# A change to a kernel

A Trainium2 kernel in raw Bass. Each change is traced through the code before it is run; then its result is given, and at the end why.

## The inputs

From the reference program:

~~~python
kernel_name = 'mk_adaln_ffn_d1_seqx_r8_fed4b7'
~~~

The reference program's inputs, by name, type and shape:

~~~text
x: float32 [32, 32, 512]
itok_B_2_6: int32 [32]
L0_cond_W_gate: float32 [1376, 512]
L0_cond_W_up: float32 [1376, 512]
L0_cond_W_down: float32 [512, 1376]
L0_cond_A_gate: float32 [1, 16, 16, 512]
L0_cond_B_gate: float32 [1, 16, 1376, 16]
L0_cond_A_up: float32 [1, 16, 16, 512]
L0_cond_B_up: float32 [1, 16, 1376, 16]
L0_cond_A_down: float32 [1, 16, 16, 1376]
L0_cond_B_down: float32 [1, 16, 512, 16]
L0_ffn_router_weight: float32 [64, 512]
L0_ffn_router_bias: float32 [64]
L0_ffn_expert_bias: float32 [64, 512]
~~~

## The kernel

This version passes the check below. Parts that the changes do not touch are left out, as marked.

~~~python
from contextlib import ExitStack
import concourse.bass as bass
from concourse import mybir
F32 = mybir.dt.float32
F32R = mybir.dt.float32r
I32 = mybir.dt.int32
ALU = mybir.AluOpType
ACT = mybir.ActivationFunctionType
AX_X = mybir.AxisListType.X
P = 128
SEQ = 32
RANK = 16
ADAPTERS = 16
H = 512
F = 1376
E = 64
BATCH = 32
TOKENS = BATCH * SEQ
HC = H // P
FC = -(-F // P)
ROWS = P // RANK
GT = ROWS * SEQ
BT = 512
BLOCKS = TOKENS // BT
assert BLOCKS == 2
GB = BT // GT
BB = BT // SEQ
GROUPS = BLOCKS * GB
TC = BT // P
MATS = 2
GU = MATS * P
A_GU = MATS * HC * RANK
# ... lines 33 to 41 stand in the diff
        self.blk = blk
        self.known = first if pair is None else None
        self.j = first + run
        self.n = blk * FC + first + run
        self.slot = (blk * FC + first) % 2
        self.fills = (blk * FC + first) // 2 + 1 + (0 if pair is None else pair)
        self.first, self.pair = first, pair
    def shift(self, by):
        if self.known is not None and self.known + by >= FC:
            return Step(self.blk + 1, self.known + by - FC)
# ... lines 52 to 58 stand in the diff
        body(Step(blk, head, pair))
        body(Step(blk, head + 1, pair))
    for j in range(FC - tail, FC):
        body(Step(blk, j))
T_ORDER = [(0, 0), (0, 1)]
for _b in range(BLOCKS):
    T_ORDER += [(_b + 1, 0), (_b, 2), (_b + 1, 1)] if _b + 1 < BLOCKS else [(_b, 2)]
def t_count(blk, m):
    return T_ORDER.index((blk, m)) + 1
def build(nc, x_t, adapter, adapter_rows, lane, masks, w_in, a_tab, b_tab, b_down_tab, router_t, router_bias,
          expert_bias, out_t):
    ctx = ExitStack()
    with ctx:
        def sb(name, shape, dt=F32):
            return ctx.enter_context(nc.sbuf_tensor(name, shape, dt))
        def bank(name):
            return ctx.enter_context(nc.psum_tensor(name, [P, 512], F32))
        def sem(name):
            return ctx.enter_context(nc.semaphore(name))
        x_raw = sb("x_raw", [P, HC, BT])
        w_raw = [sb(f"w_raw{s}", [P, HC * GU + H]) for s in range(2)]
        b_raw = [sb(f"b_raw{s}", [P, GB, GU]) for s in range(2)]
        bd_raw = sb("bd_raw", [P, GB, H])
        a_raw = sb("a_raw", [P, BATCH, A_ROW])
        x_s = [[sb(f"x_{k}{b}", [P, HC, BT], F32R) for k in ("hi", "lo")] for b in range(BLOCKS)]
        w_s = [[sb(f"w_{k}{s}", [P, HC * GU + H], F32R) for k in ("hi", "lo")] for s in range(2)]
        b_s = [[sb(f"b_{k}{s}", [P, GB, GU], F32R) for k in ("hi", "lo")] for s in range(2)]
        ad_s = [[sb(f"ad_{k}{s}", [P, BB * RANK], F32R) for k in ("hi", "lo")] for s in range(2)]
        bd_s = [sb(f"bd_{k}", [P, GB, H], F32R) for k in ("hi", "lo")]
        agu_s = [sb(f"agu_{k}", [P, MATS * HC, BB * RANK], F32R) for k in ("hi", "lo")]
        t_s = [[sb(f"t{m}_{k}", [P, BT], F32R) for k in ("hi", "lo")] for m in range(3)]
        act_s = [[sb(f"act_{k}{s}", [P, BT], F32R) for k in ("hi", "lo")] for s in range(2)]
        t_f = sb("t_f", [P, BT])
        silu = sb("silu", [P, BT])
        act_f = sb("act_f", [P, BT])
        down = sb("down", [P, HC, BT])
# ... lines 95 to 114 stand in the diff
        idx_base = sb("idx_base", [P, GROUPS], I32)
        two_chunks = sb("two_chunks", [P, GB], I32)
        idx = [sb(f"idx{s}", [P, GB], I32) for s in range(2)]
        gate_ps = bank("gate_ps")
        up_ps = bank("up_ps")
# ... lines 120 to 127 stand in the diff
        a_loaded = [sem(f"a_loaded{b}") for b in range(BLOCKS)]
        adapter_loaded = sem("adapter_loaded")
        rows_loaded = sem("rows_loaded")
        mask_loaded = sem("mask_loaded")
        small_loaded = sem("small_loaded")
# ... lines 133 to 136 left out
        ones_ready = sem("ones_ready")
        x_hi = sem("x_hi")
        x_lo = sem("x_lo")
        agu_hi = sem("agu_hi")
        agu_lo = sem("agu_lo")
        gu_hi = sem("gu_hi")
        gu_lo = sem("gu_lo")
# ... lines 144 to 146 left out
        bd_lo = sem("bd_lo")
        t_masked = sem("t_masked")
        t_hi = sem("t_hi")
        t_lo = sem("t_lo")
        t_done = sem("t_done")
# ... lines 152 to 157 stand in the diff
        act_lo = sem("act_lo")
        block_done = sem("block_done")
        down_v = sem("down_v")
        down_a = sem("down_a")
        logits_done = sem("logits_done")
        router_step = sem("router_step")
# ... lines 164 to 170 stand in the diff
        scaled_p = sem("scaled_p")
        added_v = sem("added_v")
        added_p = sem("added_p")
        mix_done = sem("mix_done")
        mixed = sem("mixed")
        stored = sem("stored")
        def raw(tile):
            return tile.bitcast(F32)
        block = ctx.enter_context(nc.Block())
# ... lines 180 to 230 stand in the diff
            pool.wait_ge(step_ready, 1)
            pool.wait_ge(idx_ready, 2)
            def gather_b(st):
                if st.reuses():
                    pool.wait_ge(gu_lo, st.n - 1)
                at = idx[st.slot]
                if st.known is not None and st.known < 2:
                    nc.gpsimd.tensor_scalar(at[:, :], idx_base[:, st.blk * GB:(st.blk + 1) * GB], st.known * ADAPTERS * RANK,
                                            None, ALU.add).then_inc(idx_step, 1)
                else:
                    nc.gpsimd.tensor_tensor(at[:, :], at[:, :], two_chunks[:, :], ALU.add).then_inc(idx_step, 1)
                pool.wait_ge(idx_step, st.n + 1)
                pool.sem_inc(idx_taken, 1)
# ... lines 244 to 289 stand in the diff
                act_copy(w_s[s][0][:, 0:HC * GU], w_raw[s][:, 0:HC * GU])
                act.wait_ge(b_loaded[s], 16 * GB * st.fills)
# ... lines 292 to 297 stand in the diff
                act_copy(ad_s[s][0][:, :].rearrange("p (b r) -> p b r", r=RANK), a_down_of(st.blk, st.j)).then_inc(d_hi, 1)
            def t_head(blk, m):
                act.wait_ge(t_masked, t_count(blk, m))
                act_copy(t_s[m][0][:, :], t_f[:, :]).then_inc(t_hi, 1)
# ... lines 302 to 370 stand in the diff
                dve.wait_ge(d_hi, st.n + 1)
                sub(w_s[s][1][:, HC * GU:], w_raw[s][:, HC * GU:], w_s[s][0][:, HC * GU:])
                view = [t[:, :].rearrange("p (b r) -> p b r", r=RANK) for t in ad_s[s]]
                sub(view[1], a_down_of(st.blk, st.j), view[0]).then_inc(d_lo, 1)
            def t_split(src, blk, m):
                if t_count(blk, m) > 1:
                    dve.wait_ge(t_lo, t_count(blk, m) - 1)
                for g in range(GB):
                    cols = slice(g * GT, (g + 1) * GT)
                    last = nc.vector.tensor_tensor(t_f[:, cols], src[:, cols], block_diag, ALU.mult)
# ... lines 381 to 431 stand in the diff
            dve.wait_ge(t_done, 1)
# ... lines 433 to 480 stand in the diff
                pe.matmul(out, w[0], x[0], start=start, stop=False, skip_group_check=True)
                pe.matmul(out, w[0], x[1], start=False, stop=False, skip_group_check=True)
                return pe.matmul(out, w[1], x[0], start=False, stop=stop, skip_group_check=True)
            def both(pair, *at):
                return [t[at] for t in pair]
# ... lines 486 to 496 stand in the diff
                        last = three(aux_ps[:, g * GT:(g + 1) * GT],
                                     both(agu_s, ALLP, m * HC + c, slice(g * P, (g + 1) * P)),
# ... lines 499 to 524 stand in the diff
                pe.wait_ge(act_lo, st.n + 1)
                first = st.known == 0
# ... lines 527 to 539 stand in the diff
                pe.wait_ge(t_lo, t_count(blk, 2))
                for h in range(HC):
                    for g in range(GB):
# ... lines 543 to 588 stand in the diff
                down_step(Step(blk, FC - 1))
# ... lines 590 to 600 stand in the diff
    from concourse import mybir as mb
    from concourse.bass_utils import run_bass_kernel_spmd
    pre = "L0_cond_"
    get = {k: np.ascontiguousarray(v) for k, v in inputs.items()}
    pad = FC * P
# ... lines 606 to 609 left out
    x_t = get["x"].reshape(TOKENS, H).T.reshape(HC, P, TOKENS).transpose(1, 0, 2)
# ... lines 611 to 613 left out
    w_in = np.concatenate([gu, wd], axis=2)
# ... lines 615 to 618 left out
    a_tab = np.concatenate([a_gu, a_down], axis=2)
    b_gu = np.stack([hidden_major(get[pre + k][0].transpose(0, 2, 1), pad).reshape(ADAPTERS * RANK, FC, P)
                     for k in ("B_gate", "B_up")], axis=2)
    b_tab = b_gu.transpose(1, 0, 2, 3).reshape(FC * ADAPTERS * RANK, GU)
    b_down = get[pre + "B_down"][0].transpose(0, 2, 1).reshape(ADAPTERS * RANK, H)
    adapter = get["itok_B_2_6"].reshape(1, BATCH)
    adapter_rows = np.repeat(adapter[0], RANK).reshape(GROUPS, P).T
    lane = (np.arange(P) % RANK).astype(np.int32).reshape(P, 1)
# ... lines 627 to 633 stand in the diff
    arrays = {k: np.ascontiguousarray(v) for k, v in arrays.items()}
    nc = bacc.Bacc("TRN2", target_bir_lowering=False, num_devices=1)
    args = {k: nc.dram_tensor(k, v.shape, mb.dt.from_np(v.dtype), kind="ExternalInput").ap() for k, v in arrays.items()}
    out = nc.dram_tensor("out_t", (P, HC, TOKENS), mb.dt.float32, kind="ExternalOutput").ap()
    build(nc, out_t=out, **args)
    got = run_bass_kernel_spmd(nc, [arrays], core_ids=[0]).results[0]["out_t"]
    return got.transpose(2, 1, 0).reshape(BATCH, SEQ, H)
~~~

## The check

Each version is built for the chip and then run in the instruction-level simulator with its race detector on. The run must end, and the outputs must be finite and agree with the reference within bounds. A version can fail by a data race, a semaphore race, a deadlock, NaN or inf, wrong values, a read of memory that it has not written, or a refusal by the build. The simulator fills memory that was never written with NaN and refuses most reads of bytes that still belong to an earlier tile.

## Change 1, to the kernel above

~~~diff
--- before.py
+++ after.py
@@ -33,9 +33,11 @@
 A_ROW = A_GU + FC * RANK
 ALL = BLOCKS * FC
 LORA_SCALE = 0.5
-HEAD = 3
-TAIL = 2
-RS = 7
+HEAD = (3, 5)
+TAIL = (0, 2)
+RS = 6
+A_POOL = 6
+LOWEST = -3.4028235e38
 class Step:
     def __init__(self, blk, first, pair=None):
         run = 0 if pair is None else 2 * pair
@@ -52,7 +54,8 @@
         return Step(self.blk, self.first + by, self.pair)
     def reuses(self):
         return self.known is None or self.n >= 2
-def steps(eng, blk, body, head=HEAD, tail=TAIL):
+def steps(eng, blk, body, tail=None):
+    head, tail = HEAD[blk], TAIL[blk] if tail is None else tail
     for j in range(head):
         body(Step(blk, j))
     with eng.Fori(0, (FC - head - tail) // 2, 1) as pair:
@@ -95,20 +98,21 @@
         logits = sb("logits", [P, TC, E])
         probs = sb("probs", [P, TC, E])
         rest = sb("rest", [P, TC, E])
-        weights = sb("weights", [P, TC, E])
-        row_max = sb("row_max", [P, TC])
         row_sum = sb("row_sum", [P, TC])
         row_inv = sb("row_inv", [P, TC])
         top8 = sb("top8", [P, TC, 8])
-        w_t = sb("w_t", [E, BT])
+        w_t = sb("w_t", [2 * E, BT], F32R)
         wsum = sb("wsum", [P, BT])
+        ebias = down[:, 0, :]
         mask = sb("mask", [P, GT + P])
         block_diag = mask[:, 0:GT]
         ident = mask[:, GT:GT + P]
-        ones = sb("ones", [E, P])
+        ident_r = sb("ident_r", [P, P], F32R)
+        ones = sb("ones", [2 * E, P], F32R)
         wr = sb("wr", [P, HC, E])
-        rbias = sb("rbias", [P, E])
-        ebias = sb("ebias", [E, H])
+        rbias = sb("rbias", [1, E])
+        ebias_hi = sb("ebias_hi", [2 * E, H], F32R)
+        ebias_lo = sb("ebias_lo", [E, H], F32R)
         lane_sb = sb("lane_sb", [P, 1], I32)
         rows_sb = sb("rows_sb", [P, GROUPS], I32)
         adapter_sb = sb("adapter_sb", [1, BATCH], I32)
@@ -120,8 +124,16 @@
         down_ps = [bank(f"down_ps{h}") for h in range(HC)]
         td_ps = bank("td_ps")
         aux_ps = bank("aux_ps")
+        x_first = sem("x_first")
+        gu_early = [sem(f"gu_early{s}") for s in range(2)]
+        early_hi = sem("early_hi")
+        early_lo = sem("early_lo")
+        a_loaded_p = sem("a_loaded_p")
+        ident_ready = sem("ident_ready")
+        ebias_hi_done = sem("ebias_hi_done")
+        ebias_lo_done = sem("ebias_lo_done")
         x_loaded = [sem(f"x_loaded{b}") for b in range(BLOCKS)]
-        x_again = [sem(f"x_again{b}") for b in range(BLOCKS)]
+        x_again = sem("x_again")
         w_loaded = [sem(f"w_loaded{s}") for s in range(2)]
         b_loaded = [sem(f"b_loaded{s}") for s in range(2)]
         bd_loaded = sem("bd_loaded")
@@ -152,6 +164,7 @@
         gate_done = sem("gate_done")
         up_done = sem("up_done")
         down_done = sem("down_done")
+        td_done = sem("td_done")
         silu_done = sem("silu_done")
         mul_done = sem("mul_done")
         act_hi = sem("act_hi")
@@ -164,7 +177,8 @@
         exp_done = sem("exp_done")
         weights_done = sem("weights_done")
         wt_done = sem("wt_done")
-        wt_copied = sem("wt_copied")
+        wt_hi = sem("wt_hi")
+        wt_lo = sem("wt_lo")
         wsum_done = sem("wsum_done")
         wsum_copied = sem("wsum_copied")
         scaled_v = sem("scaled_v")
@@ -180,51 +194,52 @@
         @block.sync
         def _(sp):
             sp.dma_start(adapter_sb[:, :], adapter).then_inc(adapter_loaded, 16)
-            sp.dma_start(rows_sb[:, :], adapter_rows).then_inc(rows_loaded, 16)
-            sp.dma_start(lane_sb[:, :], lane).then_inc(rows_loaded, 16)
-            sp.dma_start(x_raw[:, :, :], x_t[:, :, 0:BT]).then_inc(x_loaded[0], 16)
+            sp.dma_start(x_raw[:, 0:1, :], x_t[:, 0:1, 0:BT]).then_inc(x_first, 16)
+            def w_row(j):
+                return w_in[bass.ds(j, 1), :, :].rearrange("a p n -> (a p) n")
             def load_w(st):
                 if st.reuses():
                     sp.wait_ge(d_lo, st.n - 1)
-                sp.dma_start(w_raw[st.slot][:, :], w_in[bass.ds(st.j, 1), :, :].rearrange("a p n -> (a p) n")).then_inc(w_loaded[st.slot], 16)
-            def load_a(blk, b):
-                which = sp.value_load(adapter_sb[0:1, bass.ds(b, 1)], min_val=0, max_val=ADAPTERS - 1)
-                sp.dma_start(a_raw[:, bass.ds(b, 1), :].rearrange("p b n -> p (b n)"),
-                             a_tab[bass.ds(which, 1), :, :].rearrange("a p n -> (a p) n")).then_inc(a_loaded[blk], 16)
-            load_w(Step(0, 0))
-            load_w(Step(0, 1))
+                sp.dma_start(w_raw[st.slot][:, :], w_row(st.j)).then_inc(w_loaded[st.slot], 16)
+            def load_a(start, count, loaded):
+                which = [sp.value_load(adapter_sb[0:1, bass.ds(start + k, 1)], min_val=0, max_val=ADAPTERS - 1)
+                         for k in range(count)]
+                for k in range(count):
+                    sp.dma_start(a_raw[:, bass.ds(start + k, 1), :].rearrange("p b n -> p (b n)"),
+                                 a_tab[bass.ds(which[k], 1), :, :].rearrange("a p n -> (a p) n")).then_inc(loaded, 16)
+            sp.dma_start(w_raw[0][:, 0:HC * GU], w_in[0, :, 0:HC * GU]).then_inc(gu_early[0], 16)
+            sp.dma_start(rows_sb[:, :], adapter_rows).then_inc(rows_loaded, 16)
+            sp.dma_start(lane_sb[:, :], lane).then_inc(rows_loaded, 16)
+            sp.dma_start(x_raw[:, 1:, :], x_t[:, 1:, 0:BT]).then_inc(x_loaded[0], 16)
+            sp.dma_start(w_raw[1][:, 0:HC * GU], w_in[1, :, 0:HC * GU]).then_inc(gu_early[1], 16)
+            sp.wait_ge(adapter_loaded, 16)
+            with sp.Fori(0, 2, 1) as part:
+                load_a((BB - A_POOL) // 2 * part, (BB - A_POOL) // 2, a_loaded[0])
             sp.dma_start(mask[:, :], masks).then_inc(mask_loaded, 16)
-            sp.wait_ge(adapter_loaded, 16)
-            with sp.Fori(0, BB, 1) as b:
-                load_a(0, b)
-            for dst, src in ((wr[:, :, :], router_t), (rbias[:, :], router_bias), (ebias[:, :], expert_bias)):
+            for s in range(2):
+                sp.dma_start(w_raw[s][:, HC * GU:], w_in[s, :, HC * GU:]).then_inc(w_loaded[s], 16)
+            load_w(Step(0, 2))
+            for dst, src in ((wr[:, :, :], router_t), (rbias[:, :], router_bias), (ebias[0:E, :], expert_bias),
+                             (ebias[E:2 * E, :], expert_bias)):
                 sp.dma_start(dst, src).then_inc(small_loaded, 16)
             sp.wait_ge(x_lo, 1)
             sp.dma_start(x_raw[:, :, :], x_t[:, :, BT:2 * BT]).then_inc(x_loaded[1], 16)
-            load_w(Step(0, 2))
-            with sp.Fori(BB, BATCH, 1) as b:
-                load_a(1, b)
             with sp.Fori(0, (FC - 3) // 2, 1) as pair:
                 load_w(Step(0, 3, pair))
                 load_w(Step(0, 4, pair))
+                load_a(BB + 4 * pair, 4, a_loaded[1])
             load_w(Step(1, 0))
             sp.wait_ge(x_lo, 2)
-            sp.dma_start(x_raw[:, :, :], x_t[:, :, 0:BT]).then_inc(x_again[0], 16)
+            sp.dma_start(x_raw[:, :, :], x_t[:, :, 0:BT]).then_inc(x_again, 16)
             with sp.Fori(0, (FC - 1) // 2, 1) as pair:
                 load_w(Step(1, 1, pair))
                 load_w(Step(1, 2, pair))
             for blk in range(BLOCKS):
+                result = down if blk == BLOCKS - 1 else x_raw
                 for h in range(HC):
                     sp.wait_ge(mixed, blk * HC + h + 1)
-                    sp.dma_start(out_t[:, h:h + 1, blk * BT:(blk + 1) * BT], x_raw[:, h:h + 1, :]).then_inc(stored, 16)
-                if blk == 0:
-                    sp.wait_ge(stored, HC * 16)
-                    sp.dma_start(x_raw[:, :, :], x_t[:, :, BT:2 * BT]).then_inc(x_again[1], 16)
+                    sp.dma_start(out_t[:, h:h + 1, blk * BT:(blk + 1) * BT], result[:, h:h + 1, :]).then_inc(stored, 16)
             sp.wait_ge(stored, BLOCKS * HC * 16)
-        def residual(tt, blk, h, sem_scaled, sem_added, wait, count):
-            tt(down[:, h, :], down[:, h, :], wsum[:, :], ALU.mult).then_inc(sem_scaled, 1)
-            wait(sem_scaled, count)
-            tt(x_raw[:, h, :], x_raw[:, h, :], down[:, h, :], ALU.add).then_inc(sem_added, 1)
         @block.gpsimd
         def _(pool):
             nc.gpsimd.memset(two_chunks[:, :], 2 * ADAPTERS * RANK).then_inc(step_ready, 1)
@@ -244,46 +259,72 @@
                 for g in range(GB):
                     pool.indirect_dma_start(b_raw[st.slot][:, g, :], None, b_tab[:, :],
                                             bass.IndirectOffsetOnAxis(ap=at[:, g:g + 1], axis=0)).then_inc(b_loaded[st.slot], 16)
-            def sum_residual(blk):
-                pool.wait_ge(wsum_copied, blk + 1)
-                pool.wait_ge(down_a, 2 * blk + 2)
-                pool.wait_ge(x_again[blk], 16)
-                for h in (2, 3):
-                    residual(nc.gpsimd.tensor_tensor, blk, h, scaled_p, added_p, pool.wait_ge, 2 * blk + h - 1)
+            def load_a(start, count):
+                which = [pool.value_load(adapter_sb[0:1, bass.ds(start + k, 1)], min_val=0, max_val=ADAPTERS - 1)
+                         for k in range(count)]
+                for k in range(count):
+                    pool.dma_start(a_raw[:, bass.ds(start + k, 1), :].rearrange("p b n -> p (b n)"),
+                                   a_tab[bass.ds(which[k], 1), :, :].rearrange("a p n -> (a p) n")).then_inc(a_loaded_p, 16)
+            def scale_rows(blk, h):
+                nc.gpsimd.tensor_tensor(down[:, h, :], down[:, h, :], wsum[:, :], ALU.mult).then_inc(scaled_p, 1)
+            def body(st):
+                if st.known == 1 and st.blk == 0:
+                    pool.wait_ge(adapter_loaded, 16)
+                    with pool.Fori(0, 2, 1) as part:
+                        load_a(BB - A_POOL + A_POOL // 2 * part, A_POOL // 2)
+                gather_b(st)
+                if st.known == 1:
+                    if st.blk:
+                        pool.wait_ge(bd_lo, st.blk)
+                    for g in range(GB):
+                        col = st.blk * GB + g
+                        pool.indirect_dma_start(bd_raw[:, g, :], None, b_down_tab[:, :],
+                                                bass.IndirectOffsetOnAxis(ap=idx_base[:, col:col + 1], axis=0)).then_inc(bd_loaded, 16)
+                if st.blk and st.known == 4:
+                    pool.wait_ge(wsum_copied, st.blk)
+                    pool.wait_ge(down_a, 2 * st.blk)
+                    pool.wait_ge(down_v, 2 * st.blk)
+                    pool.wait_ge(x_again, 16)
+                    for h in range(HC):
+                        scale_rows(st.blk - 1, h)
+                        pool.wait_ge(scaled_p, h + 1)
+                        nc.gpsimd.tensor_tensor(x_raw[:, h, :], x_raw[:, h, :], down[:, h, :], ALU.add).then_inc(added_p, 1)
             for blk in range(BLOCKS):
-                def body(st):
-                    gather_b(st)
-                    if st.known == 1:
-                        if st.blk:
-                            pool.wait_ge(bd_lo, st.blk)
-                        for g in range(GB):
-                            col = st.blk * GB + g
-                            pool.indirect_dma_start(bd_raw[:, g, :], None, b_down_tab[:, :],
-                                                    bass.IndirectOffsetOnAxis(ap=idx_base[:, col:col + 1], axis=0)).then_inc(bd_loaded, 16)
-                    if st.blk and st.known == 4:
-                        sum_residual(st.blk - 1)
-                steps(pool, blk, body, head=5)
-            sum_residual(BLOCKS - 1)
+                steps(pool, blk, body, tail=0)
+            pool.wait_ge(wsum_copied, BLOCKS)
+            pool.wait_ge(down_a, 2 * BLOCKS)
+            pool.wait_ge(down_v, 2 * BLOCKS)
+            for h in (2, 3):
+                scale_rows(BLOCKS - 1, h)
         def act_copy(dst, src):
             return nc.scalar.activation(dst, src, ACT.Copy)
         def a_down_of(blk, j):
             return a_raw[:, blk * BB:(blk + 1) * BB, bass.ds(A_GU + j * RANK, RANK)]
-        def a_gu_of(blk, k):
-            return a_raw[:, blk * BB:(blk + 1) * BB, k * RANK:(k + 1) * RANK]
+        def a_gu_of(blk, m):
+            at = a_raw[:, blk * BB:(blk + 1) * BB, m * HC * RANK:(m + 1) * HC * RANK]
+            return at.rearrange("p b (c r) -> p c b r", r=RANK)
+        def agu_at(k, m):
+            return agu_s[k][:, m * HC:(m + 1) * HC, :].rearrange("p c (b r) -> p c b r", r=RANK)
+        def gate_bank(st):
+            return down_ps[2] if st.known == 1 and st.blk == 0 else gate_ps
+        def up_bank(st):
+            return down_ps[3] if st.known == 1 and st.blk == 0 else up_ps
         @block.scalar
         def _(act):
-            def split_x(blk):
-                act.wait_ge(x_loaded[blk], 16)
-                act_copy(x_s[blk][0][:, :, :], x_raw[:, :, :]).then_inc(x_hi, 1)
             def split_agu(blk):
-                act.wait_ge(a_loaded[blk], 16 * BB)
+                act.wait_ge(a_loaded[blk], 16 * (BB if blk else BB - A_POOL))
                 if blk:
                     act.wait_ge(t_done, 2 * blk)
-                for k in range(MATS * HC):
-                    last = act_copy(agu_s[0][:, k, :].rearrange("p (b r) -> p b r", r=RANK), a_gu_of(blk, k))
-                last.then_inc(agu_hi, 1)
+                if not blk:
+                    act.wait_ge(a_loaded_p, 16 * A_POOL)
+                for m in range(MATS):
+                    act_copy(agu_at(0, m), a_gu_of(blk, m)).then_inc(agu_hi, 1)
             def split_gu(st):
                 s, n = st.slot, st.n
+                if not st.reuses():
+                    act.wait_ge(b_loaded[s], 16 * GB)
+                    act_copy(b_s[s][0][:, :, :], b_raw[s][:, :, :]).then_inc(gu_hi, 1)
+                    return
                 act.wait_ge(w_loaded[s], 16 * st.fills)
                 if st.reuses():
                     act.wait_ge(up_done, n - 1)
@@ -292,6 +333,7 @@
                 act_copy(b_s[s][0][:, :, :], b_raw[s][:, :, :]).then_inc(gu_hi, 1)
             def split_d(st):
                 s, n = st.slot, st.n
+                act.wait_ge(w_loaded[s], 16 * st.fills)
                 if st.reuses():
                     act.wait_ge(down_done, n - 1)
                 act_copy(w_s[s][0][:, HC * GU:], w_raw[s][:, HC * GU:])
@@ -302,69 +344,80 @@
             def router_exp(blk):
                 act.wait_ge(router_step, RS * blk + 3)
                 nc.scalar.activation(probs[:, :, :], logits[:, :, :], ACT.Exp).then_inc(exp_done, 1)
-            def copy_wt(blk):
+            def head_wt(blk):
                 act.wait_ge(wt_done, blk + 1)
-                act_copy(w_t[:, :], aux_ps[0:E, :]).then_inc(wt_copied, 1)
+                act_copy(w_t[0:E, :], aux_ps[0:E, :]).then_inc(wt_hi, 1)
             def copy_wsum(blk):
                 act.wait_ge(wsum_done, blk + 1)
-                act_copy(wsum[:, :], aux_ps[:, :]).then_inc(wsum_copied, 1)
-            split_x(0)
+                act_copy(wsum[:, :], (aux_ps if blk < BLOCKS - 1 else td_ps)[:, :]).then_inc(wsum_copied, 1)
+            act.wait_ge(x_first, 16)
+            for c in range(HC):
+                if c == 1:
+                    act.wait_ge(x_loaded[0], 16)
+                act_copy(x_s[0][0][:, c, :], x_raw[:, c, :])
+                if c == 0:
+                    act.wait_ge(gu_early[0], 16)
+                act_copy(w_s[0][0][:, c * GU:(c + 1) * GU], w_raw[0][:, c * GU:(c + 1) * GU]).then_inc(early_hi, 1)
+            act.wait_ge(gu_early[1], 16)
+            act_copy(w_s[1][0][:, 0:HC * GU], w_raw[1][:, 0:HC * GU]).then_inc(early_hi, 1)
             split_gu(Step(0, 0))
             split_agu(0)
             t_head(0, 0)
             t_head(0, 1)
+            split_gu(Step(0, 1))
             for blk in range(BLOCKS):
                 def body(st):
+                    if st.blk and st.known == 2:
+                        copy_wsum(st.blk - 1)
                     split_d(st)
-                    if not (st.blk == BLOCKS - 1 and st.known == FC - 1):
+                    if not (st.known == FC - 1 or st.known == 0 and not st.blk):
                         split_gu(st.shift(1))
                     act.wait_ge(gate_done, st.n + 1)
-                    nc.scalar.activation(silu[:, :], gate_ps[:, :], ACT.Silu).then_inc(silu_done, 1)
+                    nc.scalar.activation(silu[:, :], gate_bank(st)[:, :], ACT.Silu).then_inc(silu_done, 1)
                     act.wait_ge(mul_done, st.n + 1)
                     act_copy(act_s[st.slot][0][:, :], act_f[:, :]).then_inc(act_hi, 1)
-                    if st.blk == 0 and st.known == 1:
-                        split_x(1)
                     if st.blk == 0 and st.known == 2:
-                        split_agu(1)
+                        act.wait_ge(x_loaded[1], 16)
+                        act_copy(x_s[1][0][:, :, :], x_raw[:, :, :]).then_inc(x_hi, 1)
+                        act.wait_ge(small_loaded, 64)
+                        act.wait_ge(mask_loaded, 16)
+                        act_copy(ebias_hi[:, :], ebias[:, :]).then_inc(ebias_hi_done, 1)
+                        act_copy(ident_r[:, :], ident).then_inc(ident_ready, 1)
                     if st.known == 2:
                         act.wait_ge(bd_loaded, 16 * GB * (st.blk + 1))
                         if st.blk:
-                            act.wait_ge(block_done, st.blk)
+                            act.wait_ge(block_done, HC * st.blk)
                         act_copy(bd_s[0][:, :, :], bd_raw[:, :, :]).then_inc(bd_hi, 1)
                     if st.blk and st.known == 0:
                         router_exp(st.blk - 1)
                     if st.blk and st.known == 1:
-                        copy_wt(st.blk - 1)
-                        copy_wsum(st.blk - 1)
+                        head_wt(st.blk - 1)
                 steps(act, blk, body)
                 if blk + 1 < BLOCKS:
+                    split_agu(blk + 1)
                     t_head(blk + 1, 0)
                 t_head(blk, 2)
                 if blk + 1 < BLOCKS:
                     t_head(blk + 1, 1)
-                act.wait_ge(block_done, blk + 1)
-                for h in (2, 3):
+                for h in (0, 2):
+                    act.wait_ge(block_done, HC * blk + h + 1)
                     act_copy(down[:, h, :], down_ps[h][:, :]).then_inc(down_a, 1)
             router_exp(BLOCKS - 1)
-            copy_wt(BLOCKS - 1)
+            head_wt(BLOCKS - 1)
             copy_wsum(BLOCKS - 1)
         @block.vector
         def _(dve):
             def sub(dst, src, head):
                 return nc.vector.tensor_tensor(dst, src, raw(head), ALU.subtract)
-            def split_x(blk):
-                dve.wait_ge(x_hi, blk + 1)
-                sub(x_s[blk][1][:, :, :], x_raw[:, :, :], x_s[blk][0][:, :, :]).then_inc(x_lo, 1)
             def split_agu(blk):
-                dve.wait_ge(agu_hi, blk + 1)
-                for k in range(MATS * HC):
-                    view = [t[:, k, :].rearrange("p (b r) -> p b r", r=RANK) for t in agu_s]
-                    last = sub(view[1], a_gu_of(blk, k), view[0])
-                last.then_inc(agu_lo, 1)
+                for m in range(MATS):
+                    dve.wait_ge(agu_hi, MATS * blk + m + 1)
+                    sub(agu_at(1, m), a_gu_of(blk, m), agu_at(0, m)).then_inc(agu_lo, 1)
             def split_gu(st):
                 s = st.slot
                 dve.wait_ge(gu_hi, st.n + 1)
-                sub(w_s[s][1][:, 0:HC * GU], w_raw[s][:, 0:HC * GU], w_s[s][0][:, 0:HC * GU])
+                if st.reuses():
+                    sub(w_s[s][1][:, 0:HC * GU], w_raw[s][:, 0:HC * GU], w_s[s][0][:, 0:HC * GU])
                 sub(b_s[s][1][:, :, :], b_raw[s][:, :, :], b_s[s][0][:, :, :]).then_inc(gu_lo, 1)
             def split_d(st):
                 s = st.slot
@@ -381,51 +434,48 @@
                 last.then_inc(t_masked, 1)
                 dve.wait_ge(t_hi, t_count(blk, m))
                 sub(t_s[m][1][:, :], t_f[:, :], t_s[m][0][:, :]).then_inc(t_lo, 1)
-            def tokens_experts(v):
-                return v.unsqueeze(2).to_broadcast([P, TC, E])
             def router(blk):
                 base = RS * blk
+                sums = aux_ps[:, 0:TC * E].rearrange("p (c e) -> p c e", e=E)
                 dve.wait_ge(logits_done, blk + 1)
-                dve.wait_ge(small_loaded, 48)
-                nc.vector.tensor_tensor(logits[:, :, :], aux_ps[:, 0:TC * E].rearrange("p (c e) -> p c e", e=E),
-                                        rbias[:, :].unsqueeze(1).to_broadcast([P, TC, E]), ALU.add).then_inc(router_step, 1)
+                for c in range(TC):
+                    last = nc.vector.max(top8[:, c, :], sums[:, c, :])
+                last.then_inc(router_step, 1)
                 dve.wait_ge(router_step, base + 1)
-                nc.vector.tensor_reduce(row_max[:, :], logits[:, :, :], AX_X, ALU.max).then_inc(router_step, 1)
-                dve.wait_ge(router_step, base + 2)
-                nc.vector.tensor_tensor(logits[:, :, :], logits[:, :, :], tokens_experts(row_max[:, :]),
+                nc.vector.tensor_tensor(logits[:, :, :], sums, top8[:, :, 0:1].to_broadcast([P, TC, E]),
                                         ALU.subtract).then_inc(router_step, 1)
+                for c in range(TC):
+                    last = nc.vector.match_replace(rest[:, c, :], top8[:, c, :], sums[:, c, :], LOWEST)
+                last.then_inc(router_step, 1)
+                dve.wait_ge(router_step, base + 3)
+                nc.vector.tensor_tensor(rest[:, :, :], sums, rest[:, :, :], ALU.not_equal).then_inc(router_step, 1)
                 dve.wait_ge(exp_done, blk + 1)
+                nc.vector.tensor_reduce(row_sum[:, :], probs[:, :, :], AX_X, ALU.add).then_inc(router_step, 1)
+                dve.wait_ge(router_step, base + 5)
+                nc.vector.reciprocal(row_inv[:, :], row_sum[:, :]).then_inc(router_step, 1)
+                dve.wait_ge(router_step, base + RS)
                 for c in range(TC):
-                    nc.vector.max(top8[:, c, :], probs[:, c, :])
-                nc.vector.tensor_reduce(row_sum[:, :], probs[:, :, :], AX_X, ALU.add).then_inc(router_step, 1)
-                dve.wait_ge(router_step, base + 4)
-                nc.vector.reciprocal(row_inv[:, :], row_sum[:, :]).then_inc(router_step, 1)
-                for c in range(TC):
-                    last = nc.vector.match_replace(rest[:, c, :], top8[:, c, :], probs[:, c, :], 0.0)
-                last.then_inc(router_step, 1)
-                dve.wait_ge(router_step, base + 6)
-                nc.vector.tensor_tensor(rest[:, :, :], probs[:, :, :], rest[:, :, :], ALU.subtract).then_inc(router_step, 1)
-                dve.wait_ge(router_step, base + RS)
-                nc.vector.tensor_tensor(weights[:, :, :], rest[:, :, :], tokens_experts(row_inv[:, :]),
-                                        ALU.mult).then_inc(weights_done, 1)
-            def sum_residual(blk):
-                dve.wait_ge(wsum_copied, blk + 1)
-                dve.wait_ge(x_again[blk], 16)
-                for h in (0, 1):
-                    residual(nc.vector.tensor_tensor, blk, h, scaled_v, added_v, dve.wait_ge, 2 * blk + h + 1)
+                    nc.vector.scalar_tensor_tensor(probs[:, c, :], probs[:, c, :], row_inv[:, c:c + 1], rest[:, c, :],
+                                                   ALU.mult, ALU.mult).then_inc(weights_done, 1)
+            def rest_wt(blk):
+                dve.wait_ge(wt_hi, blk + 1)
+                nc.vector.tensor_tensor(w_t[E:2 * E, :], aux_ps[0:E, :], raw(w_t[0:E, :]), ALU.subtract).then_inc(wt_lo, 1)
             def mix(blk, h):
                 dve.wait_ge(mix_done, blk * HC + h + 1)
-                if h < 2:
-                    dve.wait_ge(added_v, 2 * blk + h + 1)
-                else:
-                    dve.wait_ge(added_p, 2 * blk + h - 1)
+                dve.wait_ge(added_p, h + 1)
                 nc.vector.tensor_tensor(x_raw[:, h, :], aux_ps[:, :], x_raw[:, h, :], ALU.add).then_inc(mixed, 1)
             dve.wait_ge(rows_loaded, 32)
             nc.vector.tensor_scalar(rows_sb[:, :], rows_sb[:, :], RANK, None, ALU.mult).then_inc(idx_ready, 1)
-            nc.vector.memset(ones[:, :], 1.0).then_inc(ones_ready, 1)
+            nc.vector.memset(raw(ones[:, :]), 1.0).then_inc(ones_ready, 1)
             dve.wait_ge(idx_ready, 1)
             nc.vector.tensor_tensor(idx_base[:, :], rows_sb[:, :], lane_sb[:, :].to_broadcast([P, GROUPS]), ALU.add).then_inc(idx_ready, 1)
-            split_x(0)
+            for c in range(HC):
+                dve.wait_ge(early_hi, c + 1)
+                sub(x_s[0][1][:, c, :], x_raw[:, c, :], x_s[0][0][:, c, :])
+                at = slice(c * GU, (c + 1) * GU)
+                sub(w_s[0][1][:, at], w_raw[0][:, at], w_s[0][0][:, at]).then_inc(early_lo, 1)
+            dve.wait_ge(early_hi, HC + 1)
+            sub(w_s[1][1][:, 0:HC * GU], w_raw[1][:, 0:HC * GU], w_s[1][0][:, 0:HC * GU]).then_inc(early_lo, 1)
             split_gu(Step(0, 0))
             split_agu(0)
             dve.wait_ge(mask_loaded, 16)
@@ -433,48 +483,66 @@
             t_split(aux_ps, 0, 0)
             dve.wait_ge(t_done, 2)
             t_split(aux_ps, 0, 1)
+            split_gu(Step(0, 1))
             for blk in range(BLOCKS):
                 def body(st):
+                    if st.blk and st.known == 3:
+                        mix(st.blk - 1, 2)
+                    split_d(st)
+                    if not (st.known == FC - 1 or st.known == 0 and not st.blk):
+                        split_gu(st.shift(1))
                     if st.blk and st.known == 2:
-                        sum_residual(st.blk - 1)
-                    split_d(st)
-                    if not (st.blk == BLOCKS - 1 and st.known == FC - 1):
-                        split_gu(st.shift(1))
+                        mix(st.blk - 1, 0)
+                    if st.blk and st.known == 3:
+                        mix(st.blk - 1, 3)
                     dve.wait_ge(silu_done, st.n + 1)
                     dve.wait_ge(up_done, st.n + 1)
                     if st.known is None or st.n >= 1:
                         dve.wait_ge(act_lo, st.n)
-                    nc.vector.tensor_tensor(act_f[:, :], up_ps[:, :], silu[:, :], ALU.mult).then_inc(mul_done, 1)
+                    nc.vector.tensor_tensor(act_f[:, :], up_bank(st)[:, :], silu[:, :], ALU.mult).then_inc(mul_done, 1)
                     dve.wait_ge(act_hi, st.n + 1)
                     sub(act_s[st.slot][1][:, :], act_f[:, :], act_s[st.slot][0][:, :]).then_inc(act_lo, 1)
-                    if st.blk == 0 and st.known == 1:
-                        split_x(1)
                     if st.blk == 0 and st.known == 2:
-                        split_agu(1)
+                        dve.wait_ge(x_hi, 1)
+                        sub(x_s[1][1][:, :, :], x_raw[:, :, :], x_s[1][0][:, :, :]).then_inc(x_lo, 1)
+                        dve.wait_ge(ebias_hi_done, 1)
+                        sub(ebias_lo[:, :], ebias[0:E, :], ebias_hi[0:E, :]).then_inc(ebias_lo_done, 1)
                     if st.known == 2:
                         dve.wait_ge(bd_hi, st.blk + 1)
                         sub(bd_s[1][:, :, :], bd_raw[:, :, :], bd_s[0][:, :, :]).then_inc(bd_lo, 1)
                     if st.blk and st.known == 0:
                         router(st.blk - 1)
+                    if st.blk and st.known == 1:
+                        rest_wt(st.blk - 1)
                     if st.blk and st.known == 2:
-                        for h in range(HC):
-                            mix(st.blk - 1, h)
+                        mix(st.blk - 1, 1)
                 steps(dve, blk, body)
+                if blk + 1 < BLOCKS:
+                    split_agu(blk + 1)
                 if blk + 1 < BLOCKS:
                     dve.wait_ge(t_done, 2 * blk + 3)
                     t_split(aux_ps, blk + 1, 0)
-                dve.wait_ge(down_done, FC * (blk + 1))
+                dve.wait_ge(td_done, GB * FC * (blk + 1))
                 t_split(td_ps, blk, 2)
                 if blk + 1 < BLOCKS:
                     dve.wait_ge(t_done, 2 * blk + 4)
                     t_split(aux_ps, blk + 1, 1)
-                dve.wait_ge(block_done, blk + 1)
-                for h in (0, 1):
+                for h in (1, 3):
+                    dve.wait_ge(block_done, HC * blk + h + 1)
                     nc.vector.tensor_copy(down[:, h, :], down_ps[h][:, :]).then_inc(down_v, 1)
-            router(BLOCKS - 1)
-            sum_residual(BLOCKS - 1)
+            blk = BLOCKS - 1
+            router(blk)
+            rest_wt(blk)
+            dve.wait_ge(wsum_copied, BLOCKS)
+            dve.wait_ge(down_a, 2 * BLOCKS)
             for h in range(HC):
-                mix(BLOCKS - 1, h)
+                if h < 2:
+                    nc.vector.tensor_tensor(down[:, h, :], down[:, h, :], wsum[:, :], ALU.mult).then_inc(scaled_v, 1)
+                    dve.wait_ge(scaled_v, h + 1)
+                else:
+                    dve.wait_ge(scaled_p, HC * blk + h - 1)
+                dve.wait_ge(mix_done, HC * blk + h + 1)
+                nc.vector.tensor_tensor(down[:, h, :], down_ps[h][:, :], down[:, h, :], ALU.add).then_inc(mixed, 1)
         @block.tensor
         def _(pe):
             def three(out, w, x, start=False, stop=False):
@@ -486,11 +554,12 @@
             ALLP = slice(None)
             def a_x(blk, m):
                 if m == 0:
-                    pe.wait_ge(agu_lo, blk + 1)
-                    pe.wait_ge(x_lo, blk + 1)
+                    pe.wait_ge(agu_lo, MATS * blk + 1)
                     if blk:
+                        pe.wait_ge(x_lo, blk)
                         pe.wait_ge(t_masked, t_count(blk - 1, 1))
                 else:
+                    pe.wait_ge(agu_lo, MATS * blk + 2)
                     pe.wait_ge(t_masked, t_count(blk, 0))
                 for g in range(GB):
                     for c in range(HC):
@@ -499,26 +568,49 @@
                                      both(x_s[blk], ALLP, c, slice(g * GT, (g + 1) * GT)),
                                      start=(c == 0), stop=(c == HC - 1))
                 last.then_inc(t_done, 1)
-            def project(blk, m, s, out):
-                for c in range(HC):
-                    at = c * GU + m * P
-                    three(out[:, :], both(w_s[s], ALLP, slice(at, at + P)), both(x_s[blk], ALLP, c, ALLP), start=(c == 0))
+            def w_x(blk, m, s, out, c):
+                at = c * GU + m * P
+                three(out[:, :], both(w_s[s], ALLP, slice(at, at + P)), both(x_s[blk], ALLP, c, ALLP), start=(c == 0))
+            def b_a_x(m, s, out):
                 for g in range(GB):
                     cols = slice(g * GT, (g + 1) * GT)
                     last = three(out[:, cols], both(b_s[s], ALLP, g, slice(m * P, (m + 1) * P)), both(t_s[m], ALLP, cols),
                                  stop=(g == GB - 1))
                 return last
-            def gate_up(st):
+            def project(blk, m, s, out):
+                for c in range(HC):
+                    w_x(blk, m, s, out, c)
+                return b_a_x(m, s, out)
+            def gate(st):
                 pe.wait_ge(gu_lo, st.n + 1)
                 if st.known == 0:
                     pe.wait_ge(t_lo, t_count(st.blk, 1))
-                later = st.known is None or st.n >= 1
-                if later:
-                    pe.wait_ge(silu_done, st.n)
+                pe.wait_ge(silu_done, st.n)
                 project(st.blk, 0, st.slot, gate_ps).then_inc(gate_done, 1)
-                if later:
-                    pe.wait_ge(mul_done, st.n)
+            def up(st):
+                pe.wait_ge(mul_done, st.n)
                 project(st.blk, 1, st.slot, up_ps).then_inc(up_done, 1)
+            def first_steps():
+                for j in range(2):
+                    st = Step(0, j)
+                    for c in range(HC):
+                        if c == 0 or j == 0:
+                            pe.wait_ge(early_lo, (c if j == 0 else HC) + 1)
+                        w_x(0, 0, st.slot, gate_bank(st), c)
+                        w_x(0, 1, st.slot, up_bank(st), c)
+                a_x(0, 0)
+                a_x(0, 1)
+                for j in range(2):
+                    st = Step(0, j)
+                    pe.wait_ge(gu_lo, j + 1)
+                    if j == 0:
+                        pe.wait_ge(t_lo, t_count(0, 0))
+                    b_a_x(0, st.slot, gate_bank(st)).then_inc(gate_done, 1)
+                    if j == 0:
+                        pe.wait_ge(t_lo, t_count(0, 1))
+                    b_a_x(1, st.slot, up_bank(st)).then_inc(up_done, 1)
+                pe.wait_ge(silu_done, 2)
+                pe.wait_ge(mul_done, 2)
             def down_step(st):
                 s = st.slot
                 pe.wait_ge(d_lo, st.n + 1)
@@ -527,13 +619,13 @@
                 if first and st.blk:
                     pe.wait_ge(down_v, 2 * st.blk)
                     pe.wait_ge(down_a, 2 * st.blk)
+                for g in range(GB):
+                    cols = slice(g * GT, (g + 1) * GT)
+                    three(td_ps[:, cols], both(ad_s[s], ALLP, slice(g * P, (g + 1) * P)), both(act_s[s], ALLP, cols),
+                          start=first and g == 0).then_inc(td_done, 1)
                 for h in range(HC):
                     at = HC * GU + h * P
-                    three(down_ps[h][:, :], both(w_s[s], ALLP, slice(at, at + P)), both(act_s[s], ALLP, ALLP), start=first)
-                for g in range(GB):
-                    cols = slice(g * GT, (g + 1) * GT)
-                    last = three(td_ps[:, cols], both(ad_s[s], ALLP, slice(g * P, (g + 1) * P)), both(act_s[s], ALLP, cols),
-                                 start=first and g == 0)
+                    last = three(down_ps[h][:, :], both(w_s[s], ALLP, slice(at, at + P)), both(act_s[s], ALLP, ALLP), start=first)
                 last.then_inc(down_done, 1)
             def b_down(blk):
                 pe.wait_ge(bd_lo, blk + 1)
@@ -543,46 +635,62 @@
                         cols = slice(g * GT, (g + 1) * GT)
                         last = three(down_ps[h][:, cols], both(bd_s, ALLP, g, slice(h * P, (h + 1) * P)), both(t_s[2], ALLP, cols),
                                      stop=True)
-                last.then_inc(block_done, 1)
+                    last.then_inc(block_done, 1)
             def router_logits(blk):
-                pe.wait_ge(down_v, 2 * blk + 2)
-                pe.wait_ge(down_a, 2 * blk + 2)
-                pe.wait_ge(small_loaded, 48)
-                for t in range(TC):
-                    for c in range(HC):
+                pe.wait_ge(small_loaded, 64)
+                pe.wait_ge(ones_ready, 1)
+                pe.matmul(aux_ps[:, 0:TC * E].rearrange("p (t e) -> p t e", e=E), raw(ones[0:1, :]), rbias[:, :].rearrange("a (o e) -> a o e", o=1).to_broadcast([1, TC, E]),
+                          start=True, stop=False, skip_group_check=True)
+                for c in range(HC):
+                    pe.wait_ge((down_a, down_v)[c % 2], 2 * blk + c // 2 + 1)
+                    for t in range(TC):
                         last = pe.matmul(aux_ps[:, t * E:(t + 1) * E], down[:, c, t * P:(t + 1) * P], wr[:, c, :],
-                                         start=(c == 0), stop=(c == HC - 1))
+                                         start=False, stop=(c == HC - 1), skip_group_check=True)
                 last.then_inc(logits_done, 1)
             def turn_weights(blk):
-                pe.wait_ge(weights_done, blk + 1)
                 for t in range(TC):
-                    last = pe.transpose(aux_ps[0:E, t * P:(t + 1) * P], weights[:, t, :], ident)
+                    pe.wait_ge(weights_done, TC * blk + t + 1)
+                    last = pe.transpose(aux_ps[0:E, t * P:(t + 1) * P], probs[:, t, :], ident)
                 last.then_inc(wt_done, 1)
-            def weight_sums(blk):
-                pe.wait_ge(wt_copied, blk + 1)
-                pe.wait_ge(ones_ready, 1)
-                pe.matmul(aux_ps[:, :], ones[:, :], w_t[:, :], start=True, stop=True).then_inc(wsum_done, 1)
-            def bias_mix(blk, h):
+            def weight_sums(blk, out):
+                pe.wait_ge(wt_lo, blk + 1)
+                pe.matmul(out[:, :], ones[:, :], w_t[:, :], start=True, stop=True).then_inc(wsum_done, 1)
+            def bias_mix(h, out, start):
+                cols = slice(h * P, (h + 1) * P)
+                pe.matmul(out[:, :], ebias_hi[:, cols], w_t[:, :], start=start, stop=False, skip_group_check=True)
+                pe.matmul(out[:, :], ebias_lo[:, cols], w_t[0:E, :], start=False, stop=True,
+                          skip_group_check=True).then_inc(mix_done, 1)
+            def mix_earlier(blk, h):
                 if h == 0:
                     pe.wait_ge(wsum_copied, blk + 1)
+                    pe.wait_ge(ebias_lo_done, 1)
                 else:
                     pe.wait_ge(mixed, blk * HC + h)
-                pe.matmul(aux_ps[:, :], ebias[:, h * P:(h + 1) * P], w_t[:, :], start=True, stop=True).then_inc(mix_done, 1)
-            a_x(0, 0)
-            a_x(0, 1)
+                bias_mix(h, aux_ps, True)
+            first_steps()
             for blk in range(BLOCKS):
                 def body(st):
-                    gate_up(st)
-                    if st.known != 0:
-                        down_step(st.shift(-1))
-                    elif st.blk:
+                    if st.blk == 0 and st.known == 0:
+                        return
+                    early = st.blk == 0 and st.known == 1
+                    if not early:
+                        gate(st)
+                    if st.blk and st.known in (2, 3):
+                        mix_earlier(st.blk - 1, 0 if st.known == 2 else 3)
+                    if not early:
+                        up(st)
+                    if st.blk and st.known == 0:
                         router_logits(st.blk - 1)
                     if st.blk and st.known == 1:
                         turn_weights(st.blk - 1)
-                        weight_sums(st.blk - 1)
                     if st.blk and st.known == 2:
-                        for h in range(HC):
-                            bias_mix(st.blk - 1, h)
+                        mix_earlier(st.blk - 1, 1)
+                    if st.known != 0:
+                        down_step(st.shift(-1))
+                    if st.blk and st.known == 1:
+                        weight_sums(st.blk - 1, aux_ps)
+                    if st.blk and st.known == 2:
+                        mix_earlier(st.blk - 1, 2)
                 steps(pe, blk, body, tail=0)
                 if blk + 1 < BLOCKS:
                     a_x(blk + 1, 0)
@@ -590,11 +698,16 @@
                 if blk + 1 < BLOCKS:
                     a_x(blk + 1, 1)
                 b_down(blk)
-            router_logits(BLOCKS - 1)
-            turn_weights(BLOCKS - 1)
-            weight_sums(BLOCKS - 1)
+            blk = BLOCKS - 1
+            router_logits(blk)
+            pe.wait_ge(ident_ready, 1)
             for h in range(HC):
-                bias_mix(BLOCKS - 1, h)
+                pe.matmul(down_ps[h][:, :], ident_r[:, :], x_s[blk][0][:, h, :], start=True, stop=False, skip_group_check=True)
+                pe.matmul(down_ps[h][:, :], ident_r[:, :], x_s[blk][1][:, h, :], start=False, stop=False, skip_group_check=True)
+            turn_weights(blk)
+            weight_sums(blk, td_ps)
+            for h in range(HC):
+                bias_mix(h, down_ps[h], False)
 def kernel(**inputs):
     import numpy as np
     import concourse.bacc as bacc
@@ -627,7 +740,7 @@
     row, col = np.arange(P)[:, None], np.arange(GT)[None, :]
     masks = np.concatenate([np.where(row // RANK == col // SEQ, LORA_SCALE, 0.0), np.eye(P)], axis=1).astype(np.float32)
     router_t = get["L0_ffn_router_weight"].T.reshape(HC, P, E).transpose(1, 0, 2)
-    router_bias = np.broadcast_to(get["L0_ffn_router_bias"], (P, E))
+    router_bias = get["L0_ffn_router_bias"].reshape(1, E)
     arrays = dict(x_t=x_t, adapter=adapter, adapter_rows=adapter_rows, lane=lane, masks=masks, w_in=w_in, a_tab=a_tab,
                   b_tab=b_tab, b_down_tab=b_down, router_t=router_t, router_bias=router_bias,
                   expert_bias=get["L0_ffn_expert_bias"])
~~~

### Trace

1. The diff, hunk by hunk.
   - Constants: `HEAD`/`TAIL` per block, `RS = 6`, `A_POOL`, `LOWEST`; `steps` takes its head from `HEAD[blk]`.
   - Tiles: `weights`, `row_max` go; `w_t`, `ones` become 128-row F32R; `ident_r`, `ebias_hi`, `ebias_lo` added; `ebias` is now `down[:, 0, :]`; `rbias` is `[1, E]`.
   - Semaphores: `x_first`, `gu_early`, `early_hi/lo`, `a_loaded_p`, `ident_ready`, `ebias_*_done`, `td_done`, `wt_hi/lo` added; `x_again` becomes one semaphore.
   - SP: first loads split; `a_raw` loads regrouped; `x_raw` reload for the final result removed.
   - Pool: six `a_raw` loads; residual for block 0; `scale_rows` at the end.
   - ACT: `split_x` removed; `early_hi` loop; `x_hi` at block 0 step 2; `split_agu` moved.
   - DVE: `split_x` removed; `early_lo` loop; new router, `rest_wt`, `mix` places.
   - PE: `first_steps`, `gate`/`up`, `td_ps` before `down_ps`, seeded router bias, final mix in `down_ps`.
   - Host: `router_bias` reshaped to `(1, E)`.

2. Space. The sum is near the limit, so it is formed. With HC=4, GU=256, GB=2, BB=16, FC=11, A_ROW=128+176=304. In KiB: `x_raw` 8, `w_raw` 12, `b_raw` 4, `bd_raw` 4, `a_raw` 38, `x_s` 32, `w_s` 24, `b_s` 8, `ad_s` 4, `bd_s` 8, `agu_s` 16, `t_s` 12, `act_s` 8, `t_f`/`silu`/`act_f` 6, `down` 8: 192. Then `logits`/`probs`/`rest` 3, `w_t` 2, `wsum` 2, `mask` 1.5, `ident_r` 0.5, `ones` 0.5, `wr` 1, `rbias` 0.25, `ebias_hi/lo` 4: 14.75. That is 206.75 KiB = 211712 bytes, plus about 348 bytes of small tiles: 212060. The Trainium skill's SBUF page gives about 208 KiB usable, 212992 bytes. It fits, by somewhat less than 1,000 bytes before any padding.

3. Loops. Block 0: head 3, tail 0, 8/2 = 4 trips cover steps 3 to 10. Block 1: head 5, tail 2, 4/2 = 2 trips cover 5 to 8, then 9 and 10. PE and Pool pass `tail=0`: block 1 gives 6//2 = 3 trips. The conditional binds as `HEAD[blk], (TAIL[blk] if tail is None else tail)`. Sound.

4. Early weight loads. `w_raw[0]` columns 0:1024 signal `gu_early[0]`, the rest `w_loaded[0]` = 16. `load_w(Step(0, 2))` waits `d_lo` 1 and lifts `w_loaded[0]` to 32; step 2 has fills = 2//2+1 = 2, so it waits for 32. Does this load overwrite bytes the early split still reads? DVE's `split_d(Step(0,0))` follows the early `sub`s in its queue, and ACT's reads precede `early_hi`, on which DVE waited. Closed.

5. First products. `first_steps` writes `gate_ps`, `up_ps`, `down_ps[2]`, `down_ps[3]`, after `early_lo` 1 to 4, then 5. The x low parts precede each `early_lo` increment on DVE. `a_x(0,0)` waits `agu_lo` 1, `a_x(0,1)` waits 2 and `t_masked` 1. ACT does `split_gu(Step(0,0))`, `split_agu(0)`, two `t_head`s and `split_gu(Step(0,1))`; DVE mirrors it. `gate_done` and `up_done` reach 2, and the waits `silu_done` 2, `mul_done` 2 protect `down_ps[2]` and `[3]` before `down_step(0)` starts them. ACT step 0 needs `gate_done` 1 and `mul_done` 1, both available. No cycle here.

6. `a_raw` of block 0. SP does two trips of 5 rows (0 to 9), so `a_loaded[0]` = 160 = 16*(16-6). Pool does rows 10 to 15, so `a_loaded_p` = 96. Matches the ACT waits. Block 1: 4 trips of 4 rows, 256 = 16*16.

7. The x chain. Who increments `x_lo` now? The old increment stood in `split_x(blk)`, called for 0 and 1, giving 1 and then 2. The diff removes the definition and both calls. The replacement for block 0 is `sub(x_s[0][1][:, c, :], ...)` with no increment, followed by `sub(w_s[0][1][:, at], ...).then_inc(early_lo, 1)`. The only remaining increment is `sub(x_s[1][1][:, :, :], x_raw[:, :, :], x_s[1][0][:, :, :]).then_inc(x_lo, 1)` under `if st.blk == 0 and st.known == 2`. So `x_lo` totals 1 over the whole kernel.

8. The waits on it. PE was adapted: `if blk: pe.wait_ge(x_lo, blk)` asks for 1. SP was not: the context lines `sp.wait_ge(x_lo, 1)`, before the block 1 load of `x_raw`, and `sp.wait_ge(x_lo, 2)`, before `x_again`, remain.

9. First wait traced. SP passes `load_w(Step(0, 2))` (`d_lo` reaches 1 at step 0), issues four small loads, then waits for `x_lo` 1. The load behind that wait is the sole source of `x_loaded[1]`. ACT at block 0 step 2 does `act.wait_ge(x_loaded[1], 16)` before the copy that increments `x_hi`. DVE at step 2 does `dve.wait_ge(x_hi, 1)` before the `sub` that increments `x_lo`. The ring is SP on `x_lo`, DVE on `x_hi`, ACT on `x_loaded[1]`, back to SP. Could another source supply `x_loaded[1]`? `x_first` and `x_loaded[0]` are different semaphores, and `x_loaded[1]` has one `then_inc`. The semaphore lines left out are declarations and cannot increment. The ring does not open.

10. The second wait fails independently: even with the first passed, `x_lo` 2 exceeds the total of 1, so `x_again` never arrives, and Pool's `pool.wait_ge(x_again, 16)` could never be met either.

11. Is another fault met earlier? Before ACT step 2, `ebias` as `down[:, 0, :]` has only the two loads as writers; its readers sit behind the stuck wait. `ones` is written through `raw` with 1.0, while matmul reads it as F32R; whether the build objects to that producer dtype the Trainium skill does not say. 1.0 needs no rounding. `rest_wt` takes one PSUM input and one SBUF input, legal for VectorE.

12. Router, briefly: `router_step` goes 1 max, 2 subtract, 3 match_replace, 4 not_equal, 5 sum, 6 reciprocal; `router_exp` waits base+3, after the subtract, and the last wait is base+6 = `RS`. PE's `turn_weights` waits `weights_done`, after all DVE reads of `sums`. In the mix, `ebias_hi` over both halves of `w_t` plus `ebias_lo` over the head gives the intended sum. No fault there.

13. Weighing. The ring of step 9 is certain on every schedule and falls at block 0 step 2; the short count of step 10 would stop the kernel as well. The remaining risks are a build objection to the `ones` producer or to space, both less likely. The forecast is a hang, with SP, ACT and DVE waiting on one another through `x_lo`, `x_loaded[1]` and `x_hi`.

Verdict before the run: it deadlocks (chance of passing: 2 in 100).

### Result

The version deadlocked.

~~~text
DeadlockException: Deadlock detected!
simulate(): machine quiescent with 8 timeline(s) still parked — deadlock:
  Core 0: DVE waits for ACT, ACT waits for SP, SP waits for DVE.
  The program has branches, so an instruction said to be still to come may never run.
  Core 0: DVE is stuck at I-1067 (TensorTensor, kernel.py:411): gu_hi (Sem132) is 3 and must be >= 4. ACT I-724 (Activation, kernel.py:300) would add 1, but comes 2 instructions after I-721, where ACT is stuck; 10 more instructions would add to it.
  Core 0: ACT is stuck at I-721 (EventSemaphore, just before kernel.py:300): w_loaded1 (Sem113) is 16 and must be >= 32. SP I-224 (DMACopy, kernel.py:203) would add 16, but comes 5 instructions after I-207, where SP is stuck; 2 more instructions would add to it.
  Core 0: SP is stuck at I-207 (DMACopy, kernel.py:226): x_lo (Sem129) is 0 and must be >= 1. DVE I-1076 (TensorTensor, kernel.py:411) would add 1, but comes 5 instructions after I-1067, where DVE is stuck.
  Core 0: PE is stuck at I-1620 (RegisterAlu, just before kernel.py:549): gu_lo (Sem133) is 3 and must be >= 4. DVE I-1068 (TensorTensor, kernel.py:411) would add 1, but comes 1 instruction after I-1067, where DVE is stuck; 10 more instructions would add to it.
  Core 0: PL is stuck at I-528 (TensorTensor, kernel.py:256): gu_lo (Sem133) is 3 and must be >= 4. DVE I-1068 (TensorTensor, kernel.py:411) would add 1, but comes 1 instruction after I-1067, where DVE is stuck; 10 more instructions would add to it.
~~~

## Trying a fix

Steps 7 to 10 found it. SP I-207 waits for `x_lo` 1, whose increment DVE reaches only after `gu_hi` 4. ACT waits for `w_loaded1` 32, from SP's step 3 load behind that wait: an earlier link than step 9's `x_loaded[1]`.

~~~diff
--- before.py
+++ after.py
@@ -223,5 +223,5 @@
                              (ebias[E:2 * E, :], expert_bias)):
                 sp.dma_start(dst, src).then_inc(small_loaded, 16)
-            sp.wait_ge(x_lo, 1)
+            sp.wait_ge(early_lo, HC)
             sp.dma_start(x_raw[:, :, :], x_t[:, :, BT:2 * BT]).then_inc(x_loaded[1], 16)
             with sp.Fori(0, (FC - 3) // 2, 1) as pair:
@@ -230,5 +230,5 @@
                 load_a(BB + 4 * pair, 4, a_loaded[1])
             load_w(Step(1, 0))
-            sp.wait_ge(x_lo, 2)
+            sp.wait_ge(x_lo, 1)
             sp.dma_start(x_raw[:, :, :], x_t[:, :, 0:BT]).then_inc(x_again, 16)
             with sp.Fori(0, (FC - 1) // 2, 1) as pair:
~~~

`early_lo` 4 follows every ACT and DVE read of block 0 in `x_raw`, because DVE waits for each `early_hi` first; its fifth increment comes later on DVE. SP can then load block 1 and step 3. `x_lo` 1 covers the last split before `x_again`. No space is added. The late code, with its moved router, `mix` steps and `F32R` products, has not yet run, so a hidden race or wrong value remains the main risk. Chance of passing: 84 in 100.

The patched version passed the check.

The run shows that the two edits together pass the check; they were not tested singly, and the patched version was not run on a chip. The patch cures the fault and keeps the change whole. The block 1 load also waits for the weight `sub` at `c` 3, because the x `sub` just before it has no increment of its own and `early_lo` 4 stands on that weight `sub`. No other wait on `x_lo` needs mending: PE already asks for 1.

## Why change 1 failed

The deciding rule comes from the code: a wait must not stand ahead of work that its own increment needs, nor ask for a higher count than all the increments in the kernel add up to. Before the change, the startup `split_x(0)` on DVE raised `x_lo` without needing any load behind SP's wait, and `split_x(1)` supplied the second count. A chip would hang too; the Trainium skill's page on hangs names unsatisfiable semaphore waits as a cause.

The trace in hindsight. The forecast of a hang was right, but its ring is not the one reached. Step 7 decided it, by finding the one `x_lo` increment that is left.

Step 9, "The ring is SP on `x_lo`, DVE on `x_hi`, ACT on `x_loaded[1]`": ACT and DVE stop earlier, at the split for step 3. Step 13 repeats the slip with "through `x_lo`, `x_loaded[1]` and `x_hi`". The ring of step 9 cannot be satisfied either, but it would be reached only if those earlier waits passed.

Step 10's second fault is real by count; no run reached it alone, and the patched version asks for 1. The runs settle step 2's space doubt and step 11's `ones` doubt: the build accepted both.

To carry over. When a change moves or removes a semaphore's increments, recount every remaining wait on it on all queues. For each such wait, check whether any work behind it in its queue is needed before the new increment can be reached.
